# A change to a kernel

A Trainium2 kernel in raw Bass. Each change is traced through the code before it is run; then its result is given, and at the end why.

## The inputs

From the reference program:

~~~python
kernel_name = 'mk_vit_tower_d1_tok_img1024_r4_f052ff'
~~~

The reference program's inputs, by name, type and shape:

~~~text
x: float32 [16, 3, 96, 96]
L0_tok_W: float32 [768, 256]
L0_tok_b: float32 [256]
L0_tok_cls_token: float32 [1, 1, 256]
L0_tok_pos_embedding: float32 [1, 37, 256]
L0_tok_gamma: float32 [256]
L0_tok_beta: float32 [256]
L0_attn_key: float32 [512, 2, 256]
L0_attn_value: float32 [512, 2, 256]
L0_attn_mag_q: float32 []
L0_attn_dir_q: float32 [256, 256]
L0_attn_A_q: float32 [8, 256]
L0_attn_B_q: float32 [256, 8]
L0_attn_bias_q: float32 [256]
L0_attn_mag_v: float32 []
L0_attn_dir_v: float32 [256, 256]
L0_attn_A_v: float32 [8, 256]
L0_attn_B_v: float32 [256, 8]
L0_attn_bias_v: float32 [256]
L0_attn_k_w: float32 [256, 256]
L0_attn_k_b: float32 [256]
L0_attn_out_w: float32 [256, 256]
L0_attn_out_b: float32 [256]
L0_ffn_scale: float32 [256]
L0_ffn_gate_w: float32 [16, 256]
L0_ffn_gate_b: float32 [16]
L0_ffn_mlp1_w: float32 [16, 512, 256]
L0_ffn_mlp1_b: float32 [16, 512]
L0_ffn_mlp2_w: float32 [16, 256, 256]
L0_ffn_mlp2_b: float32 [16, 256]
~~~

## The kernel

This version passes the check below. Parts that the changes do not touch are left out, as marked.

~~~python
import concourse.bass as bass
from concourse import mybir
from contextlib import ExitStack
P = 128
IMGS, CH, SIDE, PATCH = 16, 3, 96, 16
GRID = SIDE // PATCH
POS = GRID * GRID + 1
TOK = POS * IMGS
D_IN = CH * PATCH * PATCH
E = 256
HEADS, HD = 16, 16
RANK = 8
EXPERTS, TOPK, INNER = 16, 4, 256
KC = E // P
KD = D_IN // P
PPT = P // IMGS
HPC = P // HD
TILES = [(t * P, min(P, TOK - t * P)) for t in range((TOK + P - 1) // P)]
NT = len(TILES)
HALF = TOK // 2
ADD_ROWS = POS + 2
EPS = 1e-5
ALPHA, LIMIT = 1.702, 7.0
W1_AT, W2_AT = 0, KC * 2 * INNER
B1_AT = W2_AT + KC * E
PIECES = [0, 352, 704, W2_AT, B1_AT]
W_COLS = B1_AT + 4
UNITS = 4
EARLY = (HALF + P - 1) // P
PADW = P - HD
FRESH, QKV, ATTN, ROUTE, TURN = range(5)
RING = 4
LAG = 4
def build(nc, x_t, w_tok, add_rows, add_sel, proj, dora, rows, cols, mags, gate, gate_b, b2, experts, consts, out):
    fp32, fp32r = mybir.dt.float32, mybir.dt.float32r
    ALU = mybir.AluOpType
    ACT = mybir.ActivationFunctionType
    AX = mybir.AxisListType.X
    r_dram = nc.dram_tensor("route_scratch", [EXPERTS, TOK], fp32, kind="Internal").ap()
    with ExitStack() as ctx:
        def sb(name, shape, dt=fp32):
            return ctx.enter_context(nc.sbuf_tensor(name, shape, dt))
        def sem(name):
            return ctx.enter_context(nc.semaphore(name))
        xt = sb("xt", [P, KD * TOK])
        wt = sb("wt", [P, KD, E])
        addr = sb("addr", [ADD_ROWS, E])
        addsel = sb("addsel", [ADD_ROWS, TOK])
        pw = sb("pw", [P, 4, KC, E])
        dr = sb("dr", [RANK, 4, E])
        rowb = sb("rowb", [P, 4, E])
        colb = sb("colb", [P, 3, KC])
        mag = sb("mag", [P, 2])
        gw = sb("gw", [P, KC, EXPERTS])
        gb = sb("gb", [1, EXPERTS])
        b2s = sb("b2s", [EXPERTS, E])
        cst = sb("cst", [P, 2 * P + HPC])
        ident, ones, mask = cst[:, 0:P], cst[:, P:2 * P], cst[:, 2 * P:2 * P + HPC]
        phalf = sb("phalf", [P, 2])
        wqv = sb("wqv", [P, 2, KC, E])
        ss = sb("ss", [P, 2])
        sst = sb("sst", [P, 2])
        nrm = sb("nrm", [P, 2])
        nrme = sb("nrme", [P, 2])
        nrmi = sb("nrmi", [P, 2])
        dsc = sb("dsc", [P, 2])
# ... lines 67 to 82 left out
        ex = sb("ex", [P, 2, E])
# ... lines 84 to 113 left out
        def ring_of(at, n):
            return ring[:, at * HALF:(at + n) * HALF].rearrange("p (b n) -> p b n", b=n)
        xg, sg, sr, li, sw = (ring_of(i * RING, RING) for i in range(5))
        lc, xs = ring_of(5 * RING, 2), ring_of(5 * RING + 2, 2)
        res = xt[:, 0:KC * TOK].rearrange("p (k n) -> p k n", k=KC)
        bank = [ctx.enter_context(nc.psum_tensor(f"bank{i}", [P, 512], fp32)) for i in range(8)]
        in_w = sem("in_w")
        in_x = [sem(f"in_x{t}") for t in range(NT)]
        in_add, in_dora, in_small, in_gate = sem("in_add"), sem("in_dora"), sem("in_small"), sem("in_gate")
        in_qv, in_ko = sem("in_qv"), sem("in_ko")
# ... lines 124 to 127 left out
        dve_c = sem("dve_chain")
        pool_c = sem("pool_chain")
        set_up = sem("set_up")
        dora_mm, dora_w, dora_sq, dora_sum, dora_tot, dora_nrm, dora_s = (
            sem(n) for n in ("dora_mm", "dora_w", "dora_sq", "dora_sum", "dora_tot", "dora_nrm", "dora_s"))
        emb, hg_done, h1_done, hb_done = sem("emb"), sem("hg_done"), sem("h1_done"), sem("hb_done")
        var = [sem(f"var{i}") for i in range(3)]
# ... lines 135 to 151 left out
        def acc(c, hf):
            return bank[4 + 2 * c + hf][:, 0:HALF]
        def in_flight(step):
            return [step - lag if 0 <= step - lag < NT else None for lag in (FRESH, QKV, ATTN, ROUTE, TURN)]
        def groups(t):
            pn = TILES[t][1] // IMGS
            return [(c, j, min(4, pn - j)) for c in range(KC) for j in range(0, pn, 4)]
        group_at = [sum(len(groups(i)) for i in range(t)) for t in range(NT + 1)]
        O_BANK = bank[2]
        A_BANK = bank[3]
        E_BANK = bank[4]
        T_BANK = bank[5]
        Q_BANK = bank[6]
        P_BANK = bank[7]
# ... lines 166 to 171 left out
        block = ctx.enter_context(nc.Block())
        @block.sync
        def _(sp):
            sp.dma_start(wt[:, :, :], w_tok.rearrange("(k p) n -> p k n", p=P)).then_inc(in_w, 16)
            psrc = proj.rearrange("m (k p) n -> p m k n", p=P)
            for t, (at, n_) in enumerate(TILES):
                sp.dma_start(xt[:, KD * at:KD * (at + n_)], x_t[:, KD * at:KD * (at + n_)]).then_inc(in_x[t], 16)
                if t == 0:
                    for m in range(2):
                        sp.dma_start(pw[:, m], psrc[:, m]).then_inc(in_qv, 16)
                    for m in range(2, 4):
                        sp.dma_start(pw[:, m], psrc[:, m]).then_inc(in_ko, 16)
            def load_expert(e, s):
                sp.dma_start(we[:, s, :], experts[bass.ds(e, 1), :, :].rearrange("a p n -> (a p) n")).then_inc(w_in[s], 16)
            def load_route(e, s, hf):
                cols = slice(hf * HALF, (hf + 1) * HALF)
                sp.dma_start(rb[:, s, cols], r_dram[bass.ds(e, 1), cols].to_broadcast([P, HALF])).then_inc(rb_in[s][hf], 16)
            for s in range(2):
                load_expert(s, s)
            for hf in range(2):
                cols = slice(hf * HALF, (hf + 1) * HALF)
                sp.wait_ge(rt_done, (EARLY, NT)[hf])
                sp.dma_start(r_dram[:, cols], rt[:, cols]).then_inc(r_out, 16)
                sp.wait_ge(r_out, 16 * (hf + 1))
                for s in range(2):
                    load_route(s, s, hf)
            with sp.Fori(1, EXPERTS // 2) as i:
                for s in range(2):
                    sp.wait_ge(w_lo, i * (2 * UNITS) + UNITS * (s - 1))
                    sp.wait_ge(bb_done, i * 2 + s - 1)
                    load_expert(i * 2 + s, s)
                    sp.wait_ge(sr_done, i * (2 * UNITS) + UNITS * (s - 1))
                    for hf in range(2):
                        load_route(i * 2 + s, s, hf)
            for hf in range(2):
                sp.wait_ge(res_dve, hf + 1)
                sp.wait_ge(res_act, hf + 1)
                sp.dma_start(out.rearrange("(k p) n -> p k n", p=P)[:, :, hf * HALF:(hf + 1) * HALF],
                             res[:, :, hf * HALF:(hf + 1) * HALF]).then_inc(y_out, 16)
            sp.wait_ge(y_out, 32)
        @block.gpsimd
        def _(pool):
            n = [0]
            def link(ins):
                n[0] += 1
                ins.then_inc(pool_c, 1)
                pool.wait_ge(pool_c, n[0])
# ... lines 219 to 221 left out
            def inv_root(l, t, w):
                n_ = TILES[t][1]
                pool.wait_ge(var[l], t + 1)
                nc.gpsimd.tensor_tensor(rs[0:n_, l, t, 0:w], ve[0:n_, l, t, 0:w], phalf[0:n_, 0:1].to_broadcast([n_, w]),
                                        ALU.pow).then_inc(rstd[l], 1)
            def sum_base(t):
                n_ = TILES[t][1]
                pool.wait_ge(rstd[2], t + 1)
                link(nc.gpsimd.tensor_scalar(ln[0:n_, t % 2, :], h2[0:n_, t % 2, :], mv[0:n_, 2, t, 0:1], rs[0:n_, 2, t, 0:1],
                                             ALU.subtract, ALU.mult))
                nc.gpsimd.tensor_tensor(hx[0:n_, t, :], h2[0:n_, t % 2, :], ln[0:n_, t % 2, :], ALU.add).then_inc(hx_done, 1)
            def split_tokens(t):
                at, n_ = TILES[t]
                pool.wait_ge(thi_done, t + 1)
                nc.gpsimd.tensor_tensor(tlo[:, :, at:at + n_], tt[:, :, at:at + n_], thi[:, :, at:at + n_],
                                        ALU.subtract).then_inc(tlo_done, 1)
            def add_out_b(t):
                n_ = TILES[t][1]
                pool.wait_ge(h1_done, t + 1)
                nc.gpsimd.tensor_tensor(hb[0:n_, t % 4, :], h1[0:n_, t % 2, :], rowb[0:n_, 3, :], ALU.add).then_inc(hb_done, 1)
            def spread_q(t):
                at, n_ = TILES[t]
                pn, pos = n_ // IMGS, at // IMGS
                pool.wait_ge(q_done, t + 1)
                nc.gpsimd.tensor_tensor(
                    qbd[:, 1, pos:pos + pn, :, :],
                    qt[:, t % 2, 1, 0:n_].rearrange("p (n q) -> p n q", q=IMGS).unsqueeze(2).to_broadcast([P, pn, HPC, IMGS]),
                    mask.unsqueeze(1).unsqueeze(3).to_broadcast([P, pn, HPC, IMGS]), ALU.mult).then_inc(qbd_pool, 1)
            def split_lo(s, j, n):
                pool.wait_ge(w_hi, n)
                a, b = PIECES[j], PIECES[j + 1]
                nc.gpsimd.tensor_tensor(wlo[:, s, a:b], we[:, s, a:b], whi[:, s, a:b], ALU.subtract).then_inc(w_lo, 1)
            for step in range(NT + ATTN):
                fresh, qkv, _, route_t, _ = in_flight(step)
                if route_t is not None:
                    inv_root(2, route_t, 2)
# ... lines 258 to 262 left out
                    spread_q(qkv)
                if fresh is not None:
                    inv_root(1, fresh, 1)
                if step == 0:
                    pool.wait_ge(dora_tot, 1)
                    nc.gpsimd.tensor_tensor(nrm[:, :], sst[:, :], phalf[:, 1:2].to_broadcast([P, 2]),
                                            ALU.pow).then_inc(dora_nrm, 1)
                if fresh is not None:
                    add_out_b(fresh)
                if 2 <= step < 2 + UNITS:
                    split_lo(0, step - 2, step - 1)
            inv_root(2, NT - 1, 2)
            split_tokens(NT - 1)
            sum_base(NT - 1)
            def unit(at, u, split):
                b, s, hf = u % RING, u // UNITS, (u % UNITS) // 2
                if u % 2 == 0:
                    pool.wait_ge(rb_in[s][hf], (at + 1) * 16)
                pool.wait_ge(sg_done, at * (2 * UNITS) + u + 1)
                nc.gpsimd.tensor_tensor(sr[:, b, :], sg[:, b, :], rb[:, s, hf * HALF:(hf + 1) * HALF],
                                        ALU.mult).then_inc(sr_done, 1)
                if split:
                    split_lo(1 - s, u % UNITS, at * (2 * UNITS) + u + UNITS + 1)
# ... lines 286 to 289 left out
                unit(EXPERTS // 2 - 1, u, u < UNITS)
        @block.scalar
        def _(act):
            act.dma_start(dr[:, :, :], dora).then_inc(in_dora, 16)
            for dst, src in ((addr, add_rows), (addsel, add_sel)):
                act.dma_start(dst[:, :], src).then_inc(in_add, 16)
            act.dma_start(rowb[:, :, :], rows.rearrange("(a m) n -> a m n", a=1).to_broadcast([P, 4, E])).then_inc(in_small, 16)
            act.dma_start(cst[:, :], consts).then_inc(in_small, 16)
            act.dma_start(colb[:, :, :], cols).then_inc(in_small, 16)
            act.dma_start(mag[:, :], mags.to_broadcast([P, 2])).then_inc(in_small, 16)
            act.dma_start(gw[:, :, :], gate).then_inc(in_gate, 16)
            act.dma_start(gb[:, :], gate_b).then_inc(in_gate, 16)
            act.dma_start(b2s[:, :], b2).then_inc(in_gate, 16)
            for m in range(2):
                act.wait_ge(dora_w, m + 1)
                if m:
                    act.wait_ge(dora_sq, 1)
                nc.scalar.activation(ex[:, :, :].rearrange("p k n -> p (k n)"), wqv[:, m, :, :].rearrange("p k n -> p (k n)"), ACT.Square,
                                     accum_out=ss[:, m:m + 1]).then_inc(dora_sq, 1)
            act.wait_ge(in_small, 16 * 4)
            def copy_route(t):
                at, n_ = TILES[t]
                act.wait_ge(rt_mm, t + 1)
                nc.scalar.copy(rt[:, at:at + n_], P_BANK[0:EXPERTS, 0:n_]).then_inc(rt_done, 1)
            def exp_scores(t):
                w = KC * TILES[t][1]
                act.wait_ge(s_sub, group_at[t + 1])
                nc.scalar.activation(ex[:, t % 2, 0:w], sd[:, t % 2, 0:w], ACT.Exp, scale=HD ** -0.5).then_inc(s_exp, 1)
            def scale_tokens(t):
                at, n_ = TILES[t]
                act.wait_ge(tt_mm, t + 1)
                for c in range(KC):
                    ins = nc.scalar.activation(tt[:, c, at:at + n_], T_BANK[:, c * n_:(c + 1) * n_], ACT.Copy,
                                               scale=colb[:, 2, c:c + 1])
                ins.then_inc(tt_done, 1)
                for c in range(KC):
                    ins = nc.scalar.activation(thi[:, c, at:at + n_], T_BANK[:, c * n_:(c + 1) * n_], ACT.Copy,
                                               scale=colb[:, 2, c:c + 1])
                ins.then_inc(thi_done, 1)
            def spread_p(t):
                n_ = TILES[t][1]
                act.wait_ge(pt_mm, t + 1)
                if t:
                    act.wait_ge(o_mm, t)
                for j in range(n_ // IMGS):
                    ins = nc.scalar.activation(ptb[0:n_, 0:HPC, j, :], P_BANK[0:n_, 0:P].rearrange("p (h q) -> p h q", h=HPC),
                                               ACT.Copy, scale=mask[0:n_, j:j + 1])
                ins.then_inc(pt_act, 1)
            def bias_qk(t):
                at, n_ = TILES[t]
                act.wait_ge(dora_s, 1)
# ... lines 341 to 353 left out
            def copy_out(t):
                n_ = TILES[t][1]
                act.wait_ge(o_mm, t + 1)
                nc.scalar.copy(ot[:, t % 2, :, 0:n_], O_BANK[:, 0:KC * P].rearrange("p (k n) -> p k n", k=KC)[:, :, 0:n_]
                               ).then_inc(ot_done, 1)
            def copy_normed(t):
                n_ = TILES[t][1]
                act.wait_ge(x2t_mm, t + 1)
                nc.scalar.copy(x2t[:, t % 2, :, 0:n_], T_BANK[:, 0:KC * n_].rearrange("p (k n) -> p k n", k=KC)
                               ).then_inc(x2t_done, 1)
            def exp_gate(t):
                n_ = TILES[t][1]
                act.wait_ge(g_sub, t + 1)
                nc.scalar.activation(ge[0:n_, t, :], gd[0:n_, t, :], ACT.Exp).then_inc(g_exp, 1)
            def split_hi(s, j):
                a, b = PIECES[j], PIECES[j + 1]
                nc.scalar.copy(whi[:, s, a:b], we[:, s, a:b]).then_inc(w_hi, 1)
# ... lines 371 to 385 left out
            def round_s(at, u):
                act.wait_ge(sw_done, at * (2 * UNITS) + u + 1)
                nc.scalar.copy(shi[:, u % RING, :], sw[:, u % RING, :]).then_inc(hi_done, 1)
            for step in range(NT + ATTN):
                fresh, qkv, attn, route_t, turned = in_flight(step)
                if turned is not None:
                    copy_route(turned)
                if attn is not None:
                    exp_scores(attn)
                if route_t is not None:
                    scale_tokens(route_t)
                if attn is not None:
                    spread_p(attn)
                if qkv is not None:
                    bias_qk(qkv)
                if route_t is not None:
                    exp_gate(route_t)
                if attn is not None:
                    copy_out(attn)
                if fresh is not None:
                    copy_normed(fresh)
                if 2 <= step < 2 + UNITS:
                    if step == 2:
                        act.wait_ge(w_in[0], 16)
                    split_hi(0, step - 2)
            copy_route(NT - 2)
            lin(0, 0)
            scale_tokens(NT - 1)
# ... lines 414 to 437 left out
        def _(dve):
            n = [0]
            def link(ins):
                n[0] += 1
                ins.then_inc(dve_c, 1)
                dve.wait_ge(dve_c, n[0])
# ... lines 444 to 464 left out
            def embed_stats(t):
                n_ = TILES[t][1]
                dve.wait_ge(emb, t + 1)
                stats(0, t, E_BANK[0:n_, 0:E]).then_inc(var[0], 1)
                nc.vector.scalar_tensor_tensor(out=hg[0:n_, t % 2, :], in0=E_BANK[0:n_, 0:E], scalar=mv[0:n_, 0, t, 0:1],
                                               in1=rowb[0:n_, 0, :], op0=ALU.subtract, op1=ALU.mult).then_inc(hg_done, 1)
            def embed_norm(t):
                n_ = TILES[t][1]
                dve.wait_ge(hg_done, t + 1)
                dve.wait_ge(rstd[0], t + 1)
                nc.vector.scalar_tensor_tensor(out=h1[0:n_, t % 2, :], in0=hg[0:n_, t % 2, :], scalar=rs[0:n_, 0, t, 0:1],
                                               in1=rowb[0:n_, 1, :], op0=ALU.mult, op1=ALU.add).then_inc(h1_done, 1)
                dve.wait_ge(h1_done, t + 1)
                stats(1, t, h1[0:n_, t % 2, :]).then_inc(var[1], 1)
            def attn_norm(t):
                n_ = TILES[t][1]
                dve.wait_ge(rstd[1], t + 1)
                nc.vector.tensor_scalar(x2[0:n_, t % 2, :], h1[0:n_, t % 2, :], mv[0:n_, 1, t, 0:1], rs[0:n_, 1, t, 0:1],
                                        ALU.subtract, ALU.mult).then_inc(x2_done, 1)
            def score_group(t, i):
                c, j, nj = groups(t)[i]
                k, pn = group_at[t] + i, TILES[t][1] // IMGS
                g0 = c * pn + j
                sc = bank[k % 2][:, 0:nj * P].rearrange("p (j w) -> p j w", w=P)[:, :, PADW:P]
                dve.wait_ge(s_mm, k + 1)
                link(nc.vector.tensor_reduce(mx[:, t, g0:g0 + nj], sc, AX, ALU.max))
                nc.vector.tensor_tensor(sd[:, t % 2, g0 * IMGS:(g0 + nj) * IMGS].rearrange("p (g k) -> p g k", k=IMGS), sc,
                                        mx[:, t, g0:g0 + nj].unsqueeze(2).to_broadcast([P, nj, IMGS]),
                                        ALU.subtract).then_inc(s_sub, 1)
            def softmax_end(t):
                gn = KC * (TILES[t][1] // IMGS)
                e3 = ex[:, t % 2, 0:gn * IMGS].rearrange("p (g k) -> p g k", k=IMGS)
                dve.wait_ge(s_exp, t + 1)
                link(nc.vector.tensor_reduce(sm[:, t, 0:gn], e3, AX, ALU.add))
                link(nc.vector.reciprocal(smi[:, t, 0:gn], sm[:, t, 0:gn]))
                nc.vector.tensor_tensor(pr[:, t % 2, 0:gn * IMGS].rearrange("p (g k) -> p g k", k=IMGS), e3,
                                        smi[:, t, 0:gn].unsqueeze(2).to_broadcast([P, gn, IMGS]),
                                        ALU.mult).then_inc(p_done, 1)
# ... lines 503 to 522 left out
            def spread_p(t):
                n_ = TILES[t][1]
                pn = n_ // IMGS
                dve.wait_ge(pt_mm, t + 1)
                nc.vector.tensor_tensor(
                    ptb[0:n_, HPC:HEADS, 0:pn, :],
                    A_BANK[0:n_, 0:P].rearrange("p (h q) -> p h q", h=HPC).unsqueeze(2).to_broadcast([n_, HPC, pn, IMGS]),
                    mask[0:n_, 0:pn].unsqueeze(1).unsqueeze(3).to_broadcast([n_, HPC, pn, IMGS]), ALU.mult).then_inc(pt_dve, 1)
# ... lines 531 to 544 left out
            def spread_q(t):
                at, n_ = TILES[t]
                pn, pos = n_ // IMGS, at // IMGS
                dve.wait_ge(q_done, t + 1)
                nc.vector.tensor_tensor(
                    qbd[:, 0, pos:pos + pn, :, :],
                    qt[:, t % 2, 0, 0:n_].rearrange("p (n q) -> p n q", q=IMGS).unsqueeze(2).to_broadcast([P, pn, HPC, IMGS]),
                    mask.unsqueeze(1).unsqueeze(3).to_broadcast([P, pn, HPC, IMGS]), ALU.mult).then_inc(qbd_dve, 1)
            def biases(s):
                nc.vector.tensor_copy(bb[:, s, 0:2], we[:, s, B1_AT:B1_AT + 2])
                nc.vector.tensor_scalar_add(bb[:, s, 2:4], we[:, s, B1_AT + 2:B1_AT + 4], 1.0).then_inc(bb_done, 1)
            def first(at, u, more):
# ... lines 557 to 560 left out
                nc.vector.tensor_scalar(xg[:, b, :], bank[2 * (u % 2)][:, 0:HALF], bb[:, s, j:j + 1], LIMIT,
                                        ALU.add, ALU.min).then_inc(xg_done, 1)
                if more and u % UNITS == 1:
                    next_in(dve, at, s)
                    biases(1 - s)
            def second(at, u):
                b = u % RING
                dve.wait_ge(sr_done, at * (2 * UNITS) + u + 1)
                nc.vector.tensor_scalar(lc[:, b % 2, :], li[:, b, :], LIMIT + 1, LIMIT + 1, ALU.max, ALU.min)
                nc.vector.tensor_tensor(xs[:, b % 2, :], xg[:, b, :], sr[:, b, :], ALU.mult).then_inc(xs_done, 1)
                dve.wait_ge(xs_done, at * (2 * UNITS) + u + 1)
                nc.vector.tensor_tensor(sw[:, b, :], xs[:, b % 2, :], lc[:, b % 2, :], ALU.mult).then_inc(sw_done, 1)
            def third(at, u):
                dve.wait_ge(hi_done, at * (2 * UNITS) + u + 1)
                nc.vector.tensor_tensor(slo[:, u % RING, :], sw[:, u % RING, :], shi[:, u % RING, :],
                                        ALU.subtract).then_inc(lo_done, 1)
            dve.wait_ge(in_small, 16 * 4)
            dve.wait_ge(set_up, 4)
            for step in range(NT + ATTN):
                fresh, qkv, attn, route_t, _ = in_flight(step)
                count = len(groups(attn)) if attn is not None else 0
                if route_t is not None:
                    residual(route_t)
                for i in range(0, min(2, count)):
                    score_group(attn, i)
                if route_t is not None:
                    ffn_norm(route_t)
                for i in range(2, count):
                    score_group(attn, i)
                if attn is not None:
                    softmax_end(attn)
                if fresh is not None:
                    embed_stats(fresh)
                if step == 0:
                    for m in range(2):
                        dve.wait_ge(in_qv, 32)
                        dve.wait_ge(dora_mm, m + 1)
                        nc.vector.tensor_tensor(wqv[:, m, :, :], pw[:, m, :, :],
                                                bank[6 + m][:, 0:KC * E].rearrange("p (k n) -> p k n", k=KC),
                                                ALU.add).then_inc(dora_w, 1)
                if attn is not None:
                    spread_p(attn)
                if fresh is not None:
                    embed_norm(fresh)
                if qkv is not None:
                    spread_q(qkv)
                if fresh is not None:
                    attn_norm(fresh)
                if step == 0:
                    dve.wait_ge(dora_sum, 1)
                    nc.vector.tensor_copy(sst[:, :], bank[3][:, 0:2]).then_inc(dora_tot, 1)
                    dve.wait_ge(dora_nrm, 1)
                    link(nc.vector.tensor_scalar_add(nrme[:, :], nrm[:, :], 1e-8))
                    link(nc.vector.reciprocal(nrmi[:, :], nrme[:, :]))
                    nc.vector.tensor_tensor(dsc[:, :], nrmi[:, :], mag[:, :], ALU.mult).then_inc(dora_s, 1)
                    dve.wait_ge(dora_s, 1)
                if route_t is not None:
                    choose(route_t)
                    weigh(route_t)
# ... lines 620 to 650 left out
        @block.tensor
        def _(pe):
            mm = nc.tensor.matmul
            pe.wait_ge(in_dora, 16)
            for m in range(2):
                for k in range(KC):
                    ins = mm(bank[6 + m][:, k * E:(k + 1) * E], dr[:, 2 * m, k * P:(k + 1) * P], dr[:, 2 * m + 1, :],
                             start=(k == 0), stop=True, skip_group_check=True)
                ins.then_inc(dora_mm, 1)
            pe.wait_ge(in_add, 32)
            pe.wait_ge(in_w, 16)
            def turn(dst, src, n_, done):
                for c in range(KC):
                    ins = nc.tensor.transpose(dst[:, c * n_:(c + 1) * n_], src[:, c * P:(c + 1) * P], ident[0:n_, 0:n_])
                ins.then_inc(done, 1)
            def embed(t):
                at, n_ = TILES[t]
                pe.wait_ge(in_x[t], 16)
                if t:
                    pe.wait_ge(hg_done, t)
                if t >= 2:
                    pe.wait_ge(v_done, t - 1)
                o = E_BANK[0:n_, 0:E]
                mm(o, addsel[:, at:at + n_], addr[:, :], start=True, stop=False)
                for k in range(KD):
                    ins = mm(o, xt[:, KD * at + k * n_:KD * at + (k + 1) * n_], wt[:, k, :], start=False, stop=(k == KD - 1))
                ins.then_inc(emb, 1)
            def turn_attn(t):
                n_ = TILES[t][1]
                pe.wait_ge(x2_done, t + 1)
                if t == 0:
                    pe.wait_ge(in_small, 16 * 4)
                if t:
                    pe.wait_ge(x2t_done, t)
                if t >= ROUTE:
                    pe.wait_ge(thi_done, t - ROUTE + 1)
                turn(T_BANK, x2[0:n_, t % 2, :], n_, x2t_mm)
            def turn_ffn(t):
                n_ = TILES[t][1]
                pe.wait_ge(tn_done, t + 1)
                pe.wait_ge(x2t_done, min(t + ROUTE, NT))
                if t:
                    pe.wait_ge(thi_done, t)
                turn(T_BANK, tn[0:n_, t % 2, :], n_, tt_mm)
            def queries_keys(t):
                pe.wait_ge(x2t_done, t + 1)
                if t:
                    pe.wait_ge(qk_done, t)
                else:
                    pe.wait_ge(dora_w, 2)
                    pe.wait_ge(in_ko, 32)
                for i, w in enumerate((wqv[:, 0], pw[:, 2])):
                    for c in range(KC):
                        o = (i * KC + c) * P
                        for k in range(KC):
                            ins = mm(Q_BANK[:, o:o + P], w[:, k, c * P:(c + 1) * P], x2t[:, t % 2, k, :],
                                     start=(k == 0), stop=(k == KC - 1))
                ins.then_inc(qk_mm, 1)
            def values_mm(t):
                n_ = TILES[t][1]
                pe.wait_ge(hg_done, min(t + 2, NT))
                for k in range(KC):
                    ins = mm(E_BANK[0:n_, 0:E], x2t[:, t % 2, k, 0:n_], wqv[:, 1, k, :], start=(k == 0), stop=(k == KC - 1))
                ins.then_inc(v_mm, 1)
# ... lines 715 to 730 left out
            def turn_p(t):
                n_ = TILES[t][1]
                pe.wait_ge(p_done, t + 1)
                if t:
                    pe.wait_ge(h2_done, t)
                if t >= TURN - ATTN:
                    pe.wait_ge(rt_done, t - (TURN - ATTN) + 1)
                for c, o in enumerate((P_BANK, A_BANK)):
                    ins = nc.tensor.transpose(o[0:n_, 0:P], pr[:, t % 2, c * n_:(c + 1) * n_], ident)
                ins.then_inc(pt_mm, 1)
            def mix(t):
                n_ = TILES[t][1]
                pe.wait_ge(v_done, t + 1)
                if t:
                    pe.wait_ge(ot_done, t)
                for c, spread in enumerate((pt_act, pt_dve)):
                    pe.wait_ge(spread, t + 1)
                    for h in range(HPC):
                        ins = mm(O_BANK[:, c * P:(c + 1) * P], vbd[0:n_, c, h * P:(h + 1) * P],
                                 ptb[0:n_, c * HPC + h, :, :].rearrange("p n q -> p (n q)"),
                                 start=(h == 0), stop=(h == HPC - 1))
                ins.then_inc(o_mm, 1)
            def project(t):
                n_ = TILES[t][1]
                pe.wait_ge(ot_done, t + 1)
                for k in range(KC):
                    ins = mm(A_BANK[0:n_, 0:E], ot[:, t % 2, k, 0:n_], pw[:, 3, k, :], start=(k == 0), stop=(k == KC - 1))
                ins.then_inc(a_mm, 1)
            def gate_mm(t):
                at, n_ = TILES[t]
                pe.wait_ge(tt_done, t + 1)
                pe.wait_ge(pt_act, min(t + ROUTE - ATTN + 1, NT))
                if t:
                    pe.wait_ge(rt_done, t)
                else:
                    pe.wait_ge(in_gate, 48)
                o = P_BANK[0:n_, 0:EXPERTS]
                for k in range(KC):
                    mm(o, tt[:, k, at:at + n_], gw[:, k, :], start=(k == 0), stop=False)
                mm(o, ones[0:1, 0:n_], gb[:, :], start=False, stop=True).then_inc(g_mm, 1)
            def turn_route(t):
                n_ = TILES[t][1]
                pe.wait_ge(r_done, t + 1)
                nc.tensor.transpose(P_BANK[0:EXPERTS, 0:n_], route[0:n_, t, :], ident[0:n_, 0:n_]).then_inc(rt_mm, 1)
            def exact(o, w, x, first, last):
                (w_hi_, w_lo_), (x_hi_, x_lo_) = w, x
# ... lines 777 to 779 left out
            def up(at, u):
# ... lines 781 to 792 left out
                ins.then_inc(up_mm, 1)
            def down(at, u, last=False):
                s, j, hf, b = u // UNITS, u % 2, (u % UNITS) // 2, u % RING
                if u % UNITS == 0:
# ... lines 797 to 809 left out
                    if a < b:
                        mm(acc(c, hf)[:, a - lo:b - lo], hx[0:n_, t, c * P:(c + 1) * P], ident[0:n_, a - at:b - at],
                           start=False, stop=False)
            for step in range(NT + ATTN):
                fresh, qkv, attn, route_t, turned = in_flight(step)
                if attn is not None:
                    scores(attn)
                if turned is not None:
                    turn_route(turned)
                if route_t is not None:
                    turn_ffn(route_t)
                if fresh is not None:
                    embed(fresh)
                if attn is not None:
                    turn_p(attn)
                if qkv is not None:
                    queries_keys(qkv)
                    values_mm(qkv)
                if route_t is not None:
                    gate_mm(route_t)
                if attn is not None:
                    mix(attn)
                if fresh is not None:
                    turn_attn(fresh)
                if step == 0:
                    pe.wait_ge(dora_sq, 2)
                    mm(bank[3][:, 0:2], ones, ss[:, :], start=True, stop=True).then_inc(dora_sum, 1)
                if attn is not None:
                    project(attn)
            turn_route(NT - 2)
            pe.wait_ge(tlo_done, EARLY)
            up(0, 0)
# ... lines 842 to 864 left out
def kernel(**inputs):
# ... lines 866 to 872 left out
    x_t = np.concatenate([np.zeros((D_IN, IMGS), f), x], axis=1)
    add_rows = np.concatenate([a["L0_tok_pos_embedding"][0], a["L0_tok_b"][None], a["L0_tok_cls_token"][0]])
    sel = np.zeros((ADD_ROWS, TOK), f)
# ... lines 876 to 878 left out
    sel[POS + 1, :IMGS] = 1
    def col(v):
        return v.reshape(KC, P).T
    w1 = a["L0_ffn_mlp1_w"].reshape(EXPERTS, INNER, 2, KC, P).transpose(0, 4, 3, 2, 1).reshape(EXPERTS, P, -1)
    w2 = a["L0_ffn_mlp2_w"].reshape(EXPERTS, E, KC, P).transpose(0, 3, 2, 1).reshape(EXPERTS, P, -1)
    b1 = a["L0_ffn_mlp1_b"].reshape(EXPERTS, KC, P, 2).transpose(0, 2, 3, 1).reshape(EXPERTS, P, 4)
    consts = np.zeros((P, 2 * P + HPC), f)
    consts[:, :P] = np.eye(P)
    consts[:, P:2 * P] = 1
    consts[np.arange(P), 2 * P + np.arange(P) // HD] = 1
    arrays = {
        "x_t": np.concatenate([x_t[:, at:at + n].reshape(KD, P, n).transpose(1, 0, 2).reshape(P, KD * n) for at, n in TILES], axis=1), "w_tok": a["L0_tok_W"], "add_rows": add_rows, "add_sel": sel,
        "proj": np.stack([a["L0_attn_dir_q"].T, a["L0_attn_dir_v"].T, a["L0_attn_k_w"].T, a["L0_attn_out_w"].T]),
        "dora": np.stack([a["L0_attn_A_q"], a["L0_attn_B_q"].T, a["L0_attn_A_v"], a["L0_attn_B_v"].T], axis=1),
        "rows": np.stack([a["L0_tok_gamma"], a["L0_tok_beta"], a["L0_attn_bias_v"], a["L0_attn_out_b"]]),
        "cols": np.stack([col(a["L0_attn_bias_q"]), col(a["L0_attn_k_b"]), col(a["L0_ffn_scale"])], axis=1),
        "mags": np.stack([a["L0_attn_mag_q"], a["L0_attn_mag_v"]]).reshape(1, 2),
        "gate": a["L0_ffn_gate_w"].T.reshape(KC, P, EXPERTS).transpose(1, 0, 2),
        "gate_b": a["L0_ffn_gate_b"].reshape(1, EXPERTS), "b2": a["L0_ffn_mlp2_b"],
        "experts": np.concatenate([w1, w2, b1], axis=2), "consts": consts,
    }
    arrays = {k: np.ascontiguousarray(v) for k, v in arrays.items()}
    nc = bacc.Bacc("TRN2", target_bir_lowering=False, num_devices=1)
    args = [nc.dram_tensor(f"in_{k}", v.shape, mb.dt.from_np(v.dtype), kind="ExternalInput").ap()
            for k, v in arrays.items()]
    out = nc.dram_tensor("out", [E, TOK], mb.dt.float32, kind="ExternalOutput").ap()
# ... lines 905 to 908 left out
~~~

## The check

Each version is built for the chip and then run in the instruction-level simulator with its race detector on. The run must end, and the outputs must be finite and agree with the reference within bounds. A version can fail by a data race, a semaphore race, a deadlock, NaN or inf, wrong values, a read of memory that it has not written, or a refusal by the build. The simulator fills memory that was never written with NaN and refuses most reads of bytes that still belong to an earlier tile. The race detector takes semaphore waits and drains, with what follows from them, as order. Queue order serves between TensorE's matmuls and transposes, except in the row-tile case below; on another engine it does not order a compute instruction's write after an earlier compute instruction's read, whatever the distance. It also counts as data races, when nothing orders them, two engines on one PSUM bank and 32-partition quadrant, reads included; two matmuls from different row tiles of one tiling mode into one bank and quadrant; and two Pool instructions in which different Q7 cores both read or both write the same 16 partitions, the cores being counted from each operand's start partition. A wait on an engine's compute instruction covers its earlier compute instructions. Most reads of SBUF or PSUM bytes last written under another tensor's name are refused, padding included.

## Change 1, to the kernel above

~~~diff
--- before.py
+++ after.py
@@ -21,6 +21,12 @@
 ADD_ROWS = POS + 2
 EPS = 1e-5
 ALPHA, LIMIT = 1.702, 7.0
+MASK_AT = 2 * P
+COL_AT = MASK_AT + HPC
+MAG_AT = COL_AT + 3 * KC
+GATE_AT = MAG_AT + 2
+CONST_COLS = GATE_AT + KC * EXPERTS
+WARM = 4
 W1_AT, W2_AT = 0, KC * 2 * INNER
 B1_AT = W2_AT + KC * E
 PIECES = [0, 352, 704, W2_AT, B1_AT]
@@ -31,7 +37,7 @@
 FRESH, QKV, ATTN, ROUTE, TURN = range(5)
 RING = 4
 LAG = 4
-def build(nc, x_t, w_tok, add_rows, add_sel, proj, dora, rows, cols, mags, gate, gate_b, b2, experts, consts, out):
+def build(nc, x_t, w_tok, add_rows, add_sel, proj, dora, rows, gate_b, b2, experts, consts, out):
     fp32, fp32r = mybir.dt.float32, mybir.dt.float32r
     ALU = mybir.AluOpType
     ACT = mybir.ActivationFunctionType
@@ -49,13 +55,13 @@
         pw = sb("pw", [P, 4, KC, E])
         dr = sb("dr", [RANK, 4, E])
         rowb = sb("rowb", [P, 4, E])
-        colb = sb("colb", [P, 3, KC])
-        mag = sb("mag", [P, 2])
-        gw = sb("gw", [P, KC, EXPERTS])
         gb = sb("gb", [1, EXPERTS])
         b2s = sb("b2s", [EXPERTS, E])
-        cst = sb("cst", [P, 2 * P + HPC])
-        ident, ones, mask = cst[:, 0:P], cst[:, P:2 * P], cst[:, 2 * P:2 * P + HPC]
+        cst = sb("cst", [P, CONST_COLS])
+        ident, ones, mask = cst[:, 0:P], cst[:, P:2 * P], cst[:, MASK_AT:COL_AT]
+        colb = cst[:, COL_AT:MAG_AT].rearrange("p (m k) -> p m k", m=3)
+        mag = cst[:, MAG_AT:GATE_AT]
+        gw = cst[:, GATE_AT:CONST_COLS].rearrange("p (k n) -> p k n", k=KC)
         phalf = sb("phalf", [P, 2])
         wqv = sb("wqv", [P, 2, KC, E])
         ss = sb("ss", [P, 2])
@@ -117,7 +123,7 @@
         lc, xs = ring_of(5 * RING, 2), ring_of(5 * RING + 2, 2)
         res = xt[:, 0:KC * TOK].rearrange("p (k n) -> p k n", k=KC)
         bank = [ctx.enter_context(nc.psum_tensor(f"bank{i}", [P, 512], fp32)) for i in range(8)]
-        in_w = sem("in_w")
+        in_first = [sem(f"in_first{half}") for half in range(2)]
         in_x = [sem(f"in_x{t}") for t in range(NT)]
         in_add, in_dora, in_small, in_gate = sem("in_add"), sem("in_dora"), sem("in_small"), sem("in_gate")
         in_qv, in_ko = sem("in_qv"), sem("in_ko")
@@ -128,6 +134,7 @@
         dve_c = sem("dve_chain")
         pool_c = sem("pool_chain")
         set_up = sem("set_up")
+        zeros = sem("zeros")
         dora_mm, dora_w, dora_sq, dora_sum, dora_tot, dora_nrm, dora_s = (
             sem(n) for n in ("dora_mm", "dora_w", "dora_sq", "dora_sum", "dora_tot", "dora_nrm", "dora_s"))
         emb, hg_done, h1_done, hb_done = sem("emb"), sem("hg_done"), sem("h1_done"), sem("hb_done")
@@ -172,15 +179,23 @@
         block = ctx.enter_context(nc.Block())
         @block.sync
         def _(sp):
-            sp.dma_start(wt[:, :, :], w_tok.rearrange("(k p) n -> p k n", p=P)).then_inc(in_w, 16)
             psrc = proj.rearrange("m (k p) n -> p m k n", p=P)
-            for t, (at, n_) in enumerate(TILES):
-                sp.dma_start(xt[:, KD * at:KD * (at + n_)], x_t[:, KD * at:KD * (at + n_)]).then_inc(in_x[t], 16)
-                if t == 0:
-                    for m in range(2):
-                        sp.dma_start(pw[:, m], psrc[:, m]).then_inc(in_qv, 16)
-                    for m in range(2, 4):
-                        sp.dma_start(pw[:, m], psrc[:, m]).then_inc(in_ko, 16)
+            wsrc = w_tok.rearrange("(k p) n -> p k n", p=P)
+            def load_tile(t, k0, k1, done):
+                at, n_ = TILES[t]
+                cols = slice(KD * at + k0 * n_, KD * at + k1 * n_)
+                sp.dma_start(xt[:, cols], x_t[:, cols]).then_inc(done, 16)
+            for half in range(2):
+                k0, k1 = half * KD // 2, (half + 1) * KD // 2
+                sp.dma_start(wt[:, k0:k1, :], wsrc[:, k0:k1, :]).then_inc(in_first[half], 16)
+                load_tile(0, k0, k1, in_first[half])
+            for m in range(2):
+                sp.dma_start(pw[:, m], psrc[:, m]).then_inc(in_qv, 16)
+            load_tile(1, 0, KD, in_x[1])
+            for m in range(2, 4):
+                sp.dma_start(pw[:, m], psrc[:, m]).then_inc(in_ko, 16)
+            for t in range(2, NT):
+                load_tile(t, 0, KD, in_x[t])
             def load_expert(e, s):
                 sp.dma_start(we[:, s, :], experts[bass.ds(e, 1), :, :].rearrange("a p n -> (a p) n")).then_inc(w_in[s], 16)
             def load_route(e, s, hf):
@@ -251,7 +266,16 @@
                 pool.wait_ge(w_hi, n)
                 a, b = PIECES[j], PIECES[j + 1]
                 nc.gpsimd.tensor_tensor(wlo[:, s, a:b], we[:, s, a:b], whi[:, s, a:b], ALU.subtract).then_inc(w_lo, 1)
-            for step in range(NT + ATTN):
+            inv_root(0, 0, 1)
+            inv_root(1, 0, 1)
+            add_out_b(0)
+            inv_root(0, 1, 1)
+            pool.wait_ge(dora_tot, 1)
+            nc.gpsimd.tensor_tensor(nrm[:, :], sst[:, :], phalf[:, 1:2].to_broadcast([P, 2]), ALU.pow).then_inc(dora_nrm, 1)
+            inv_root(1, 1, 1)
+            spread_q(0)
+            add_out_b(1)
+            for step in range(ATTN, NT + ATTN):
                 fresh, qkv, _, route_t, _ = in_flight(step)
                 if route_t is not None:
                     inv_root(2, route_t, 2)
@@ -263,14 +287,9 @@
                     spread_q(qkv)
                 if fresh is not None:
                     inv_root(1, fresh, 1)
-                if step == 0:
-                    pool.wait_ge(dora_tot, 1)
-                    nc.gpsimd.tensor_tensor(nrm[:, :], sst[:, :], phalf[:, 1:2].to_broadcast([P, 2]),
-                                            ALU.pow).then_inc(dora_nrm, 1)
-                if fresh is not None:
                     add_out_b(fresh)
-                if 2 <= step < 2 + UNITS:
-                    split_lo(0, step - 2, step - 1)
+                if step < ATTN + UNITS:
+                    split_lo(0, step - ATTN, step - ATTN + 1)
             inv_root(2, NT - 1, 2)
             split_tokens(NT - 1)
             sum_base(NT - 1)
@@ -290,14 +309,11 @@
                 unit(EXPERTS // 2 - 1, u, u < UNITS)
         @block.scalar
         def _(act):
-            act.dma_start(dr[:, :, :], dora).then_inc(in_dora, 16)
             for dst, src in ((addr, add_rows), (addsel, add_sel)):
                 act.dma_start(dst[:, :], src).then_inc(in_add, 16)
             act.dma_start(rowb[:, :, :], rows.rearrange("(a m) n -> a m n", a=1).to_broadcast([P, 4, E])).then_inc(in_small, 16)
+            act.dma_start(dr[:, :, :], dora).then_inc(in_dora, 16)
             act.dma_start(cst[:, :], consts).then_inc(in_small, 16)
-            act.dma_start(colb[:, :, :], cols).then_inc(in_small, 16)
-            act.dma_start(mag[:, :], mags.to_broadcast([P, 2])).then_inc(in_small, 16)
-            act.dma_start(gw[:, :, :], gate).then_inc(in_gate, 16)
             act.dma_start(gb[:, :], gate_b).then_inc(in_gate, 16)
             act.dma_start(b2s[:, :], b2).then_inc(in_gate, 16)
             for m in range(2):
@@ -306,7 +322,7 @@
                     act.wait_ge(dora_sq, 1)
                 nc.scalar.activation(ex[:, :, :].rearrange("p k n -> p (k n)"), wqv[:, m, :, :].rearrange("p k n -> p (k n)"), ACT.Square,
                                      accum_out=ss[:, m:m + 1]).then_inc(dora_sq, 1)
-            act.wait_ge(in_small, 16 * 4)
+            act.wait_ge(in_small, 16 * 2)
             def copy_route(t):
                 at, n_ = TILES[t]
                 act.wait_ge(rt_mm, t + 1)
@@ -386,28 +402,28 @@
             def round_s(at, u):
                 act.wait_ge(sw_done, at * (2 * UNITS) + u + 1)
                 nc.scalar.copy(shi[:, u % RING, :], sw[:, u % RING, :]).then_inc(hi_done, 1)
-            for step in range(NT + ATTN):
+            copy_normed(0)
+            bias_qk(0)
+            copy_normed(1)
+            for step in range(ATTN, NT + ATTN):
                 fresh, qkv, attn, route_t, turned = in_flight(step)
                 if turned is not None:
                     copy_route(turned)
-                if attn is not None:
-                    exp_scores(attn)
+                exp_scores(attn)
                 if route_t is not None:
                     scale_tokens(route_t)
-                if attn is not None:
-                    spread_p(attn)
+                spread_p(attn)
                 if qkv is not None:
                     bias_qk(qkv)
                 if route_t is not None:
                     exp_gate(route_t)
-                if attn is not None:
-                    copy_out(attn)
+                copy_out(attn)
                 if fresh is not None:
                     copy_normed(fresh)
-                if 2 <= step < 2 + UNITS:
-                    if step == 2:
+                if step < ATTN + UNITS:
+                    if step == ATTN:
                         act.wait_ge(w_in[0], 16)
-                    split_hi(0, step - 2)
+                    split_hi(0, step - ATTN)
             copy_route(NT - 2)
             lin(0, 0)
             scale_tokens(NT - 1)
@@ -574,46 +590,49 @@
                 dve.wait_ge(hi_done, at * (2 * UNITS) + u + 1)
                 nc.vector.tensor_tensor(slo[:, u % RING, :], sw[:, u % RING, :], shi[:, u % RING, :],
                                         ALU.subtract).then_inc(lo_done, 1)
-            dve.wait_ge(in_small, 16 * 4)
+            nc.vector.memset(ex[:, :, :], 0.0).then_inc(zeros, 1)
+            dve.wait_ge(in_small, 16 * 2)
             dve.wait_ge(set_up, 4)
-            for step in range(NT + ATTN):
+            embed_stats(0)
+            embed_norm(0)
+            for m in range(2):
+                dve.wait_ge(in_qv, 32)
+                dve.wait_ge(dora_mm, m + 1)
+                nc.vector.tensor_tensor(wqv[:, m, :, :], pw[:, m, :, :],
+                                        bank[6 + m][:, 0:KC * E].rearrange("p (k n) -> p k n", k=KC), ALU.add).then_inc(dora_w, 1)
+            attn_norm(0)
+            embed_stats(1)
+            dve.wait_ge(dora_sum, 1)
+            nc.vector.tensor_copy(sst[:, :], A_BANK[:, 0:2]).then_inc(dora_tot, 1)
+            embed_norm(1)
+            dve.wait_ge(dora_nrm, 1)
+            link(nc.vector.tensor_scalar_add(nrme[:, :], nrm[:, :], 1e-8))
+            link(nc.vector.reciprocal(nrmi[:, :], nrme[:, :]))
+            nc.vector.tensor_tensor(dsc[:, :], nrmi[:, :], mag[:, :], ALU.mult).then_inc(dora_s, 1)
+            dve.wait_ge(dora_s, 1)
+            spread_q(0)
+            attn_norm(1)
+            values(0)
+            for step in range(ATTN, NT + ATTN):
                 fresh, qkv, attn, route_t, _ = in_flight(step)
-                count = len(groups(attn)) if attn is not None else 0
                 if route_t is not None:
                     residual(route_t)
-                for i in range(0, min(2, count)):
+                for i in range(2):
                     score_group(attn, i)
                 if route_t is not None:
                     ffn_norm(route_t)
-                for i in range(2, count):
+                for i in range(2, len(groups(attn))):
                     score_group(attn, i)
-                if attn is not None:
-                    softmax_end(attn)
+                softmax_end(attn)
                 if fresh is not None:
                     embed_stats(fresh)
-                if step == 0:
-                    for m in range(2):
-                        dve.wait_ge(in_qv, 32)
-                        dve.wait_ge(dora_mm, m + 1)
-                        nc.vector.tensor_tensor(wqv[:, m, :, :], pw[:, m, :, :],
-                                                bank[6 + m][:, 0:KC * E].rearrange("p (k n) -> p k n", k=KC),
-                                                ALU.add).then_inc(dora_w, 1)
-                if attn is not None:
-                    spread_p(attn)
+                spread_p(attn)
                 if fresh is not None:
                     embed_norm(fresh)
                 if qkv is not None:
                     spread_q(qkv)
                 if fresh is not None:
                     attn_norm(fresh)
-                if step == 0:
-                    dve.wait_ge(dora_sum, 1)
-                    nc.vector.tensor_copy(sst[:, :], bank[3][:, 0:2]).then_inc(dora_tot, 1)
-                    dve.wait_ge(dora_nrm, 1)
-                    link(nc.vector.tensor_scalar_add(nrme[:, :], nrm[:, :], 1e-8))
-                    link(nc.vector.reciprocal(nrmi[:, :], nrme[:, :]))
-                    nc.vector.tensor_tensor(dsc[:, :], nrmi[:, :], mag[:, :], ALU.mult).then_inc(dora_s, 1)
-                    dve.wait_ge(dora_s, 1)
                 if route_t is not None:
                     choose(route_t)
                     weigh(route_t)
@@ -651,35 +670,42 @@
         @block.tensor
         def _(pe):
             mm = nc.tensor.matmul
-            pe.wait_ge(in_dora, 16)
-            for m in range(2):
-                for k in range(KC):
-                    ins = mm(bank[6 + m][:, k * E:(k + 1) * E], dr[:, 2 * m, k * P:(k + 1) * P], dr[:, 2 * m + 1, :],
-                             start=(k == 0), stop=True, skip_group_check=True)
-                ins.then_inc(dora_mm, 1)
-            pe.wait_ge(in_add, 32)
-            pe.wait_ge(in_w, 16)
+            def warm_up():
+                pe.wait_ge(zeros, 1)
+                for _ in range(WARM):
+                    mm(bank[0][:, 0:E], ex[:, 0, 0:P], ex[:, 0, :], start=True, stop=True)
+            def dora_update():
+                pe.wait_ge(in_dora, 16)
+                for m in range(2):
+                    for k in range(KC):
+                        ins = mm(bank[6 + m][:, k * E:(k + 1) * E], dr[:, 2 * m, k * P:(k + 1) * P], dr[:, 2 * m + 1, :],
+                                 start=(k == 0), stop=True, skip_group_check=True)
+                    ins.then_inc(dora_mm, 1)
             def turn(dst, src, n_, done):
                 for c in range(KC):
                     ins = nc.tensor.transpose(dst[:, c * n_:(c + 1) * n_], src[:, c * P:(c + 1) * P], ident[0:n_, 0:n_])
                 ins.then_inc(done, 1)
             def embed(t):
                 at, n_ = TILES[t]
-                pe.wait_ge(in_x[t], 16)
                 if t:
+                    pe.wait_ge(in_x[t], 16)
                     pe.wait_ge(hg_done, t)
                 if t >= 2:
                     pe.wait_ge(v_done, t - 1)
                 o = E_BANK[0:n_, 0:E]
-                mm(o, addsel[:, at:at + n_], addr[:, :], start=True, stop=False)
                 for k in range(KD):
-                    ins = mm(o, xt[:, KD * at + k * n_:KD * at + (k + 1) * n_], wt[:, k, :], start=False, stop=(k == KD - 1))
+                    if t == 0 and k % (KD // 2) == 0:
+                        pe.wait_ge(in_first[2 * k // KD], 32)
+                    mm(o, xt[:, KD * at + k * n_:KD * at + (k + 1) * n_], wt[:, k, :], start=(k == 0), stop=False)
+                if t == 0:
+                    pe.wait_ge(in_add, 32)
+                ins = mm(o, addsel[:, at:at + n_], addr[:, :], start=False, stop=True)
                 ins.then_inc(emb, 1)
             def turn_attn(t):
                 n_ = TILES[t][1]
                 pe.wait_ge(x2_done, t + 1)
                 if t == 0:
-                    pe.wait_ge(in_small, 16 * 4)
+                    pe.wait_ge(in_small, 16 * 2)
                 if t:
                     pe.wait_ge(x2t_done, t)
                 if t >= ROUTE:
@@ -763,7 +789,7 @@
                 if t:
                     pe.wait_ge(rt_done, t)
                 else:
-                    pe.wait_ge(in_gate, 48)
+                    pe.wait_ge(in_gate, 32)
                 o = P_BANK[0:n_, 0:EXPERTS]
                 for k in range(KC):
                     mm(o, tt[:, k, at:at + n_], gw[:, k, :], start=(k == 0), stop=False)
@@ -810,32 +836,36 @@
                     if a < b:
                         mm(acc(c, hf)[:, a - lo:b - lo], hx[0:n_, t, c * P:(c + 1) * P], ident[0:n_, a - at:b - at],
                            start=False, stop=False)
-            for step in range(NT + ATTN):
+            warm_up()
+            embed(0)
+            dora_update()
+            embed(1)
+            turn_attn(0)
+            pe.wait_ge(dora_sq, 2)
+            mm(A_BANK[:, 0:2], ones, ss[:, :], start=True, stop=True).then_inc(dora_sum, 1)
+            queries_keys(0)
+            values_mm(0)
+            for step in range(ATTN, NT + ATTN):
                 fresh, qkv, attn, route_t, turned = in_flight(step)
-                if attn is not None:
-                    scores(attn)
+                scores(attn)
+                if step == ATTN:
+                    turn_attn(1)
                 if turned is not None:
                     turn_route(turned)
                 if route_t is not None:
                     turn_ffn(route_t)
                 if fresh is not None:
                     embed(fresh)
-                if attn is not None:
-                    turn_p(attn)
+                turn_p(attn)
                 if qkv is not None:
                     queries_keys(qkv)
                     values_mm(qkv)
                 if route_t is not None:
                     gate_mm(route_t)
-                if attn is not None:
-                    mix(attn)
+                mix(attn)
                 if fresh is not None:
                     turn_attn(fresh)
-                if step == 0:
-                    pe.wait_ge(dora_sq, 2)
-                    mm(bank[3][:, 0:2], ones, ss[:, :], start=True, stop=True).then_inc(dora_sum, 1)
-                if attn is not None:
-                    project(attn)
+                project(attn)
             turn_route(NT - 2)
             pe.wait_ge(tlo_done, EARLY)
             up(0, 0)
@@ -882,18 +912,20 @@
     w1 = a["L0_ffn_mlp1_w"].reshape(EXPERTS, INNER, 2, KC, P).transpose(0, 4, 3, 2, 1).reshape(EXPERTS, P, -1)
     w2 = a["L0_ffn_mlp2_w"].reshape(EXPERTS, E, KC, P).transpose(0, 3, 2, 1).reshape(EXPERTS, P, -1)
     b1 = a["L0_ffn_mlp1_b"].reshape(EXPERTS, KC, P, 2).transpose(0, 2, 3, 1).reshape(EXPERTS, P, 4)
-    consts = np.zeros((P, 2 * P + HPC), f)
+    consts = np.zeros((P, CONST_COLS), f)
     consts[:, :P] = np.eye(P)
-    consts[:, P:2 * P] = 1
-    consts[np.arange(P), 2 * P + np.arange(P) // HD] = 1
+    consts[:, P:MASK_AT] = 1
+    consts[np.arange(P), MASK_AT + np.arange(P) // HD] = 1
+    for i, name in enumerate(("L0_attn_bias_q", "L0_attn_k_b", "L0_ffn_scale")):
+        consts[:, COL_AT + i * KC:COL_AT + (i + 1) * KC] = col(a[name])
+    consts[:, MAG_AT:GATE_AT] = np.stack([a["L0_attn_mag_q"], a["L0_attn_mag_v"]]).reshape(1, 2)
+    consts[:, GATE_AT:] = a["L0_ffn_gate_w"].T.reshape(KC, P, EXPERTS).transpose(1, 0, 2).reshape(P, -1)
+    tiles = [x_t[:, at:at + n].reshape(KD, P, n).transpose(1, 0, 2).reshape(P, KD * n) for at, n in TILES]
     arrays = {
-        "x_t": np.concatenate([x_t[:, at:at + n].reshape(KD, P, n).transpose(1, 0, 2).reshape(P, KD * n) for at, n in TILES], axis=1), "w_tok": a["L0_tok_W"], "add_rows": add_rows, "add_sel": sel,
+        "x_t": np.concatenate(tiles, axis=1), "w_tok": a["L0_tok_W"], "add_rows": add_rows, "add_sel": sel,
         "proj": np.stack([a["L0_attn_dir_q"].T, a["L0_attn_dir_v"].T, a["L0_attn_k_w"].T, a["L0_attn_out_w"].T]),
         "dora": np.stack([a["L0_attn_A_q"], a["L0_attn_B_q"].T, a["L0_attn_A_v"], a["L0_attn_B_v"].T], axis=1),
         "rows": np.stack([a["L0_tok_gamma"], a["L0_tok_beta"], a["L0_attn_bias_v"], a["L0_attn_out_b"]]),
-        "cols": np.stack([col(a["L0_attn_bias_q"]), col(a["L0_attn_k_b"]), col(a["L0_ffn_scale"])], axis=1),
-        "mags": np.stack([a["L0_attn_mag_q"], a["L0_attn_mag_v"]]).reshape(1, 2),
-        "gate": a["L0_ffn_gate_w"].T.reshape(KC, P, EXPERTS).transpose(1, 0, 2),
         "gate_b": a["L0_ffn_gate_b"].reshape(1, EXPERTS), "b2": a["L0_ffn_mlp2_b"],
         "experts": np.concatenate([w1, w2, b1], axis=2), "consts": consts,
     }
~~~

### Trace

1. Hunks in order.
- Constants: `MASK_AT`=256, `COL_AT`=264, `MAG_AT`=270, `GATE_AT`=272, `CONST_COLS`=304, `WARM`=4. `build` loses three arguments.
- SBUF: `colb`, `mag`, `gw` become views of `cst`.
- Semaphores: `in_w` becomes `in_first[0..1]`; `zeros` is new.
- SP: `wt` and tile 0 of `xt` load in halves; the other loads are reordered.
- Pool, ACT, DVE, PE: steps 0 and 1 are peeled and the loops start at `ATTN`=2. PE adds `warm_up` on `bank[0]` and `ex`, defers `turn_attn(1)` past `scores(0)`, puts `embed(0)` before `dora_update`, and moves the `addsel` product last.
- Wait counts: `in_small` 64 to 32, `in_gate` 48 to 32.
- Host: `consts` packs the three arrays.

2. Sizes. TOK=37·16=592, so NT=5 with tiles 128,128,128,128,80; KD=6, KC=2. The packed columns are 6+2+32=40 floats, and the removed tensors were 6+2+32 floats, so SBUF growth is zero.

3. Packing. Host `consts[:, COL_AT + i * KC:...]` is m-major then k, matching `"p (m k) -> p m k"`. The gate is reshaped to `(P,-1)` from [P,KC,EXPERTS], matching `"p (k n) -> p k n"`. The magnitudes broadcast from (1,2). The mask writes columns 256 to 263. The `arrays` order x_t, w_tok, add_rows, add_sel, proj, dora, rows, gate_b, b2, experts, consts equals the new `build` parameter order. Nothing is misplaced.

4. Counts. `in_small` now has two DMAs, `rowb` and `cst`, total 32; ACT, DVE and PE each wait for 32. `in_gate` has `gb` and `b2s`, total 32. Who covers PE's read of `gw` in `cst`? `turn_attn(0)` waits `in_small` 32 earlier on the same engine. `colb` and `mag` readers follow the ACT and DVE waits. Pool reads `rowb` after `h1_done` and `mask` after `q_done`, both downstream of engines that waited. Whether an omitted Pool line waits on `in_small` cannot be seen.

5. First loads. Each `in_first[half]` receives 16 from a `wt` half and 16 from an `xt` half, waited as 32, the full total, which the Trainium skill's DMA page requires before data counts as landed. `embed(0)` waits at k=0 on `in_first[0]` and at k=3 on `in_first[2*3//6]`=`in_first[1]`. The columns `k0*n_` to `k1*n_` are 0..384 and 384..768; k=2 ends at 384. Tiles 1 to 4 use `in_x[t]`, still signalled by `load_tile`.

6. Accumulation in `embed`. `start=(k == 0)` opens the group and the `addsel` matmul with `stop=True` closes it, with no other group in bank 4 between. K=39 for `addsel` begins at partition 0, as do the K=128 operands, so no second row-tile position is involved. The sum order changes only rounding.

7. Warm-up. DVE memsets `ex`, `zeros` rises to 1, and PE waits for it. Operands are [128,128] and [128,256], output 256 fp32 columns in bank 0: legal. Can ACT's Square overwrite `ex` while PE reads? ACT waits `dora_w` 1, raised by a DVE instruction after `dora_mm` 1, raised by PE after `warm_up` on its queue. PE completes matmuls in order, so this is closed. The memset precedes the same DVE signal, which closes the write-write pair. Bank 0 is next written by PE's scores, in queue order.

8. PE against DVE at the start.
- PE: `embed(0)` needs only DMAs; then `dora_update`; `embed(1)` waits `hg_done` 1.
- DVE: `embed_stats(0)` gives `hg_done` 1; `embed_norm(0)` needs `rstd[0]` 1 from Pool's first `inv_root`; then both `wqv` adds need `dora_mm` 1 and 2, already issued by PE without dependence on DVE's later work.
- `attn_norm(0)` needs `rstd[1]` 1, Pool's second item. `embed_stats(1)` needs `emb` 2, which PE supplies.
- DVE `dora_sum` needs PE `turn_attn(0)` (`x2_done` 1, given) and `dora_sq` 2, from ACT after `dora_w` 2.

9. Pool against DVE. Could Pool's `dora_tot` wait block `embed_norm(1)`? `inv_root(0, 1, 1)` precedes that wait, and it needs only `var[0]` 2. DVE raises `dora_tot` before `embed_norm(1)`. Then `dora_nrm` feeds `dora_s`; `inv_root(1, 1, 1)` takes `var[1]` 2. `spread_q(0)` on both engines needs `q_done` 1: ACT does `copy_normed(0)`, then `bias_qk(0)` after `dora_s` (its remaining lines are left out). PE reaches `queries_keys(0)` after `x2t_done` 1, `dora_w` 2 and `in_ko` 32. DVE's `attn_norm(1)` has `rstd[1]` 2. No loop forms.

10. Deferred `turn_attn(1)`. ACT now sits at `copy_normed(1)` until `x2t_mm` 2, which comes after all four groups of `scores(0)`. Does `scores(0)` need ACT's later `exp_scores(0)`? The body is left out; the printed consumer is DVE `score_group(0, 0..3)`, which needs `s_mm` alone and raises `s_sub`, without ACT. DVE reaches it after `values(0)`, fed by `values_mm(0)` before the scores. After that PE issues `turn_attn(1)`, ACT copies, `exp_scores(0)` runs and `softmax_end(0)` follows. `queries_keys(1)` gets `x2t_done` 2. The printed waits advance.

11. Banks.
- Bank 5: `turn_attn(1)` waits `x2t_done` 1; `turn_attn(2)` waits 2.
- Bank 4: `embed(1)` after `hg_done` 1, the last reader; `values_mm(0)` after `hg_done` 2; `embed(2)` after `v_done` 1.
- Bank 3: the two-column sum is read before `dora_tot`; `turn_p(0)` waits `p_done` 1, a later DVE instruction.
- Banks 6 and 7: `queries_keys(0)` waits `dora_w` 2; `turn_p(0)` follows `p_done`. The DVE read of bank 6 needs `dora_mm` 1, while PE may be in bank 7.

12. Slot reuse. `attn_norm(2)` writes `x2` slot 0 after DVE waited `s_mm`, later on PE than `turn_attn(0)`. `attn_norm(3)` writes slot 1 after step 3's `s_mm`, later than `turn_attn(1)`. `h1` slot 0 is rewritten by `embed_norm(2)` after `rstd[0]` 3, on Pool after `add_out_b(0)`; DVE's own earlier reads of it are covered through `x2_done`, PE and `s_mm`. The `stats` body is left out, but its calls keep the order (0,0),(1,0),(0,1),(1,1), and `attn_norm(0)`'s wait on `rstd[1]` follows `var[1]` 1 before the third.

13. Loop bodies. Steps 2 to 6 give attn 0 to 4, never None. Tile 4 has pn=5, so four groups, enough for `range(2)`. `split_lo` and `split_hi` still run at steps 2 to 5 with the same arguments. `group_at` counts are unchanged.

14. Weighing. No fault appears in the printed lines. The riskiest new access is ACT's write of `ex` against PE's warm-up read, closed by `act.wait_ge(dora_w, m + 1)`. The riskiest reorder is `turn_attn(1)` behind `scores(0)`, closed by score groups that need no ACT work. The remaining doubt lies in omitted waits of `scores` and `values`. The forecast is a pass.

Verdict before the run: it passes the check (chance of passing: 86 in 100).

### Result

The version passed the check.

## Why change 1 passed

A near version failed with a semaphore race:

~~~text
SemaphoreRace: PE (I-1458) waits for semaphore $100 in_w >= 16, which can be met by SP (I-52) (incremented it to 16) and also by SP (I-54) (incremented it to 32): on hardware the wait may pass after either.
~~~

From that version to this one:

~~~diff
--- before.py
+++ after.py
@@ -124,5 +124,5 @@
         res = xt[:, 0:KC * TOK].rearrange("p (k n) -> p k n", k=KC)
         bank = [ctx.enter_context(nc.psum_tensor(f"bank{i}", [P, 512], fp32)) for i in range(8)]
-        in_w = sem("in_w")
+        in_first = [sem(f"in_first{half}") for half in range(2)]
         in_x = [sem(f"in_x{t}") for t in range(NT)]
         in_add, in_dora, in_small, in_gate = sem("in_add"), sem("in_dora"), sem("in_small"), sem("in_gate")
@@ -182,19 +182,19 @@
             psrc = proj.rearrange("m (k p) n -> p m k n", p=P)
             wsrc = w_tok.rearrange("(k p) n -> p k n", p=P)
-            def load_tile(t, k0, k1):
+            def load_tile(t, k0, k1, done):
                 at, n_ = TILES[t]
                 cols = slice(KD * at + k0 * n_, KD * at + k1 * n_)
-                sp.dma_start(xt[:, cols], x_t[:, cols]).then_inc(in_x[t], 16)
+                sp.dma_start(xt[:, cols], x_t[:, cols]).then_inc(done, 16)
             for half in range(2):
                 k0, k1 = half * KD // 2, (half + 1) * KD // 2
-                sp.dma_start(wt[:, k0:k1, :], wsrc[:, k0:k1, :]).then_inc(in_w, 16)
-                load_tile(0, k0, k1)
+                sp.dma_start(wt[:, k0:k1, :], wsrc[:, k0:k1, :]).then_inc(in_first[half], 16)
+                load_tile(0, k0, k1, in_first[half])
             for m in range(2):
                 sp.dma_start(pw[:, m], psrc[:, m]).then_inc(in_qv, 16)
-            load_tile(1, 0, KD)
+            load_tile(1, 0, KD, in_x[1])
             for m in range(2, 4):
                 sp.dma_start(pw[:, m], psrc[:, m]).then_inc(in_ko, 16)
             for t in range(2, NT):
-                load_tile(t, 0, KD)
+                load_tile(t, 0, KD, in_x[t])
             def load_expert(e, s):
                 sp.dma_start(we[:, s, :], experts[bass.ds(e, 1), :, :].rearrange("a p n -> (a p) n")).then_inc(w_in[s], 16)
@@ -696,6 +696,5 @@
                 for k in range(KD):
                     if t == 0 and k % (KD // 2) == 0:
-                        pe.wait_ge(in_w, 16 * (2 * k // KD + 1))
-                        pe.wait_ge(in_x[0], 16 * (2 * k // KD + 1))
+                        pe.wait_ge(in_first[2 * k // KD], 32)
                     mm(o, xt[:, KD * at + k * n_:KD * at + (k + 1) * n_], wt[:, k, :], start=(k == 0), stop=False)
                 if t == 0:
~~~

The easiest place to break was the split first load. Tile 0 and `wt` now arrive in two halves, and `embed(0)` must start on the first half without the second.

The near version gave both `wt` halves one semaphore, `in_w`, and both tile 0 halves `in_x[0]`, then waited `in_w` for `16 * (2 * k // KD + 1)`, which is 16 at k=0. The message says that `in_w >= 16` can be met by SP I-52 or by SP I-54: two DMAs in flight with nothing ordering their completions. These are likely the two `wt` halves, the only increments of `in_w`. The Trainium skill's DMA page says the same for the chip: engines finish independently, so increments from a second DMA can fill the count before the first has fully landed.

Here each half has its own semaphore. `in_first[half]` receives 16 from the `wt` half and 16 from the tile half, and PE executes `pe.wait_ge(in_first[2 * k // KD], 32)`. At k=0 and k=3 that names `in_first[0]` and `in_first[1]`. Since 32 is the full total, the wait cannot pass before both DMAs have landed, whichever is first. The rule comes from the message and the skill page.

The trace in hindsight. The forecast was right. Step 5 decided it: it recounted the 16 plus 16 on `in_first[half]` and tied the wait of 32 to the full total. Step 14 ranked other places as riskiest and did not name this split. Steps 4, 9, 10 and 12 rested partly on left-out lines (Pool's omitted lines, `bias_qk`, `scores`, `values`, `stats`); the pass settles for the simulator that the omitted waits suffice, and nothing about the chip.

To carry over. When one load is split into several DMAs in flight, check that each wait on a shared semaphore asks for the total of all increments outstanding on it, save those ordered after the wait or after the increments it counts; any other partial count needs a semaphore of its own.
